# A change to a kernel

A Trainium2 kernel in raw Bass. Each change is traced through the code before it is run; then its result is given, and at the end why.

## The inputs

From the reference program:

~~~python
kernel_name = 'mk_vit_tower_d1_tok_img1024_r4_5d6909'
~~~

The reference program's inputs, by name, type and shape:

~~~text
x: float32 [16, 3, 96, 96]
L0_tok_W: float32 [768, 256]
L0_tok_b: float32 [256]
L0_tok_class_token: float32 [1, 1, 256]
L0_tok_pos_emb: float32 [1, 37, 256]
L0_attn_w_qkv: float32 [256, 768]
L0_attn_w_o: float32 [256, 256]
L0_ffn_w_queries: float32 [256, 256]
L0_ffn_keys: float32 [4, 128, 2, 32]
L0_ffn_down_embed: float32 [4096, 256]
L0_ffn_up_embed: float32 [4096, 256]
L0_ffn_w_gate: float32 [512, 256]
L0_ffn_w_up: float32 [512, 256]
L0_ffn_w_down: float32 [256, 512]
~~~

## The kernel

This version passes the check below. Parts that the changes do not touch are left out, as marked.

~~~python
import concourse.bass as bass
from concourse import mybir
from contextlib import ExitStack
F32 = mybir.dt.float32
F16 = mybir.dt.float16
F32R = mybir.dt.float32r
BF16 = mybir.dt.bfloat16
U32 = mybir.dt.uint32
ALU = mybir.AluOpType
ACT = mybir.ActivationFunctionType
AX = mybir.AxisListType
B, CIN, IMG, PATCH = 16, 3, 96, 16
SIDE = IMG // PATCH
D = 256
S = SIDE * SIDE + 1
T = B * S
KC_TOK = CIN * PATCH * PATCH // 128
KC_OPEN = 3
DC = D // 128
H, DK = 16, 16
QR = 32
RT = 128 // QR
HR = H // RT
PER = 111 // S
GROUPS = [(b, min(PER, B - b)) for b in range(0, B, PER)]
ROWS = PER * S
FULL = B // PER
LEFT = B - FULL * PER
PAIRS = H // 2
FH, NK, FN, TOPK = 4, 128, 32, 8
SLOTS = FH * TOPK
E = 4096
EX = E // NK
INTER = 512
IC = INTER // 128
Q = 4
QL = 2
TT = 32
TILES = -(-T // 128)
TP = TILES * 128
BANK = 512
HALF = T // 2
ACT_HEADS = (1, 2)
POOL_HEADS = (3,)
SEGS = [4, 4, 4, 4, 16]
ROUND = 8
RING = 4
FREE_FROM = EX - 1
GATED = 16
EXP_AT = 18
SPLITS = 4
EPS = 1e-5
WSCALE = float(2 ** 14)
NEG = -1e30
C_ID = 0
C_COS = C_ID + 128
C_SIN = C_COS + S
C_CAUSAL = C_SIN + S
C_HEAD = C_CAUSAL + S
C_PAR = C_HEAD + HR
C_IOTA = C_PAR + 2 * DK
C_QUAD = C_IOTA + 128
C_ALL = C_QUAD + QL
def valid(j):
    return min(TT, (T - j * 128) // Q)
def vit_tower(nc, patches, w_tok, pos_rows, add_rows, w_qkv, w_o, wq_t, keys_pairs, down_t, up_e,
              gate_t, up_t, wdown_t, consts, out):
    ctx = ExitStack()
    with ctx:
        def sb(name, shape, dt=F32):
            return ctx.enter_context(nc.sbuf_tensor(name, shape, dt))
        def sem(name):
            return ctx.enter_context(nc.semaphore(name))
        con = sb("con", [128, C_ALL])
        ident = con[:, C_ID:C_ID + 128]
        ident_h = sb("ident_h", [128, 128], BF16)
        causal_h = sb("causal_h", [128, S], BF16)
        slot_a_words = RING * 2 * QL * EX * ROUND // 2
        w_words = DC * D + 2 * FH // 2 * NK + 2 * TP
        late = sb("late", [128, max(slot_a_words, w_words)])
        A = late[:, 0:slot_a_words].bitcast(F16).rearrange("p (i c a x t) -> p i c a x t", i=RING, c=ROUND // 2, a=2 * QL, x=EX)
        w_at = [0]
        def late_part(*dims):
            width = dims[0] * dims[1]
            w_at[0] += width
            return late[:, w_at[0] - width:w_at[0]].rearrange("p (a b) -> p a b", a=dims[0])
        wqT = late_part(DC, D)
        keys2 = late_part(2, FH // 2 * NK)
        qT = late_part(2, TP)
        downT = sb("downT", [128, IC, D])
        ue = sb("ue", [128, EX, D])
        rows = sb("rows", [128, TILES * D])
        hnT = rows[:, 0:DC * T].rearrange("p (k t) -> p k t", k=DC)
        resid = rows[:, :].rearrange("p (j d) -> p j d", j=TILES)
        actT = sb("actT", [128, IC, T])
        de = sb("de", [128, 2, DC, 256])
        de_hi = sb("de_hi", [128, SPLITS, DC, 256], F32R)
        de_lo = sb("de_lo", [128, SPLITS, DC, 256], F32R)
        gate_hi = sb("gate_hi", [128, DC, INTER], F32R)
        gate_lo = sb("gate_lo", [128, DC, INTER], F32R)
        hn_hi = sb("hn_hi", [128, DC, T], F32R)
        hn_lo = sb("hn_lo", [128, DC, T], F32R)
        big_base = nc.sbuf_base
        big = sb("big", [128, EX * T])
        sil = big[:, :].rearrange("p (e t) -> p e t", e=EX)
        at = 0
        def part(width):
            nonlocal at
            at += width
            assert at <= EX * T
            return big[:, at - width:at]
        tok_words = KC_TOK * (T + D)
        early = part(max(tok_words, 2 * B * HR * S))
        patchT = early[:, 0:KC_TOK * T].rearrange("p (k t) -> p k t", k=KC_TOK)
        wtok = early[:, KC_TOK * T:tok_words].rearrange("p (k n) -> p k n", k=KC_TOK)
        kexp = early[:, 0:2 * B * HR * S].rearrange("p (a b h s) -> p a b h s", a=2, b=B, h=HR)
        slot_words = max(14 * D, RING * ROUND * 128 // 2)
        slots_base = nc.sbuf_base
        slots = sb("slots", [128, slot_words])
        slots_h = slots[:, :].bitcast(F16)
        R = slots_h[:, 0:RING * ROUND * 128].rearrange("p (i c y t) -> p i c y t", i=RING, c=ROUND // 2, y=128)
        patch_hi = nc.alloc_sbuf_tensor_at("patch_hi", [128, KC_TOK, T], F32R, offset=slots_base)
        up_raw = slots[:, 6 * D:10 * D].rearrange("p (k n) -> p k n", k=DC)
        gate_raw = slots[:, 10 * D:14 * D].rearrange("p (k n) -> p k n", k=DC)
        up_hi = nc.alloc_sbuf_tensor_at("up_hi", [128, DC, INTER], F32R, offset=slots_base + 4 * 2 * D)
        up_lo = nc.alloc_sbuf_tensor_at("up_lo", [128, DC, INTER], F32R, offset=slots_base + 4 * 10 * D)
        vT = slots[:, DC * T:3 * DC * T].rearrange("p (k b two s) -> p k b two s", k=DC, b=B, two=2)
        ue_flat = ue[:, :, :].rearrange("p e n -> p (e n)")
        qpad = ue_flat[:, 0:2 * PER * (FULL * ROWS + S)].rearrange("p (a x) -> p a x", a=2)
        vblk = ue_flat[:, 2 * PER * (FULL * ROWS + S):2 * PER * (FULL * ROWS + S) + B * D].rearrange("p (b c) -> p b c", b=B)
        patch_lo = nc.alloc_sbuf_tensor_at("patch_lo", [128, KC_TOK, T], F32R, offset=big_base)
        wtok_lo = nc.alloc_sbuf_tensor_at("wtok_lo", [128, KC_TOK, D], F32R, offset=big_base + 4 * KC_TOK * T)
        def wtok_hi(k):
            return (gate_hi, gate_lo)[k // 4][:, k % 4 // 2, k % 2 * D:(k % 2 + 1) * D]
        xnT = actT[:, :, :].rearrange("p c t -> p (c t)")[:, 0:DC * T].rearrange("p (k t) -> p k t", k=DC)
        wqkv = part(DC * 3 * D).rearrange("p (k n) -> p k n", k=DC)
        q_left = part(2 * LEFT * S).rearrange("p (a s) -> p a s", a=2)
        wo = part(DC * D).rearrange("p (k n) -> p k n", k=DC)
        posful = part(D)
        addend = part(D)
        h = part(len(GROUPS) * D).rearrange("p (g n) -> p g n", n=D)
        pr = part(2 * H * S).rearrange("p (g h s) -> p g h s", g=2, h=H)
        pT = part(2 * PAIRS * ROWS).rearrange("p (g c r) -> p g c r", g=2, c=PAIRS)
# ... lines 144 to 155 left out
        cand = sb("cand", [128, FH, TOPK, TOPK])
        best = sb("best", [128, TILES, FH, TOPK])
        besti = sb("besti", [128, FH, TOPK], U32)
        sel = sb("sel", [128, 2, FH, TOPK], U32)
# ... lines 160 to 163 left out
        over = sb("over", [128, FH, TOPK])
        ex = sb("ex", [128, TILES, FH, TOPK])
        den = sb("den", [128, TILES, FH])
        pack = sb("pack", [128, TILES, 4, SLOTS], F16)
        packT = sb("packT", [128, TILES, 4, TT], F16)
        eqx = sb("eqx", [128, ROUND // 2, EX, 2], F16)
        wsel = sb("wsel", [128, TILES, TT // 2, 2, QL, 2], F16)
        fin = xn
        sg = (slots[:, 6 * D:6 * D + T], rows[:, 0:T])
        kT = slots[:, 0:DC * T].rearrange("p (a t) -> p a t", a=DC)
        ps = ctx.enter_context(nc.psum_tensor("ps", [128, 8, 512], F32))
        def flat(bank, width):
            return ps[:, bank:bank + 2, :].rearrange("p a c -> p (a c)")[:, 0:width]
        def dense_bank(e):
            return 2 + 2 * (e % 2) if e < GATED else (2, 4, 0)[(e - GATED) % 3]
        def halves(tile):
            return tile.rearrange("p (a t) -> p a t", a=2)
        h_dram = nc.dram_tensor("h_scratch", (T, D), F32, kind="Internal").ap()
# ... lines 182 to 184 left out
        tok_hi, tok_lo = sem("tok_hi"), sem("tok_lo")
        ld_qkv, ld_wo, ld_nat, ld_ue = sem("ld_qkv"), sem("ld_wo"), sem("ld_nat"), sem("ld_ue")
        ld_de = [sem("ld_de0"), sem("ld_de1")]
        ld_res, st_h = sem("ld_res"), sem("st_h")
# ... lines 189 to 207 left out
        split_ready = sem("split_ready")
        pe_s, sil_ready = sem("pe_s"), sem("sil_ready")
        lg_ready, lg_exp, slots_ready = sem("lg_ready"), sem("lg_exp"), sem("slots_ready")
        pe_p, g_ready, pe_out, fin_ready = sem("pe_p"), sem("g_ready"), sem("pe_out"), sem("fin_ready")
        rounds = [(j, t0, min(ROUND, valid(j) - t0)) for j in range(TILES) for t0 in range(0, valid(j), ROUND)]
        NG = len(GROUPS)
        NG_BANKS = 6
        def load_experts(queue, e2, slot):
            queue.dma_start(de[:, slot, :, :],
                            down_t[:, e2 * 256:(e2 + 1) * 256].rearrange("(k p) n -> p k n", p=128)
                            ).then_inc(ld_de[slot], 16)
        block = ctx.enter_context(nc.Block())
        @block.sync
        def _(sp):
# ... lines 222 to 238 left out
            up_v = up_e.rearrange("(e p) n -> p e n", p=128)
            w = EX // 4
            def load_up(c):
                sp.wait_ge(pe_wo, NG)
                sp.dma_start(ue[:, c * w:(c + 1) * w, :], up_v[:, c * w:(c + 1) * w, :]).then_inc(ld_ue, 16)
            for e2 in range(2, EX // 2):
                sp.wait_ge(split_ready, 2 * (e2 - 1))
                load_experts(sp, e2, e2 % 2)
# ... lines 247 to 249 left out
            sp.wait_ge(st_h, 16 * NG)
            sp.wait_ge(pe_s, EX)
            sp.wait_ge(gu_done, IC)
            for j in range(TILES):
                r = Q * valid(j)
                sp.dma_start(resid[0:r, j, :], h_dram[j * 128:j * 128 + r, :]).then_inc(ld_res, 16)
            for j in range(TILES):
                r = Q * valid(j)
                sp.wait_ge(fin_ready, j + 1)
                sp.dma_start(out[j * 128:j * 128 + r, :], fin[0:r, j % 2, :]).then_inc(st_out[j % 2], 16)
            for i in range(2):
                sp.wait_ge(st_out[i], 16 * len(range(i, TILES, 2)))
        @block.gpsimd
        def _(pool):
            nc.gpsimd.memset(nhalf[:, :], -0.5).then_inc(pool_chain, 1)
            nc.gpsimd.memset(qpad, 0.0).then_inc(s_zero, 1)
            nc.gpsimd.memset(qT[:, :, (TILES - 1) * 128:TP], 0.0).then_inc(s_zero, 1)
            def rstd(i, gi):
                r = GROUPS[gi][1] * S
                pool.wait_ge(var_ready, i + 1)
                nc.gpsimd.tensor_scalar(veps[0:r, i % 2, :], mv[0:r, i % 2, 1:2], EPS, None, ALU.add).then_inc(pool_chain, 1)
                pool.wait_ge(pool_chain, i + 2)
                nc.gpsimd.tensor_tensor(rs[0:r, i % 2, :], veps[0:r, i % 2, :], nhalf[0:r, :], ALU.pow).then_inc(rstd_ready, 1)
# ... lines 273 to 280 left out
            def probabilities(gi):
                r = GROUPS[gi][1] * S
                pool.wait_ge(rden_ready, gi + 1)
                nc.gpsimd.tensor_tensor(pr[0:r, gi % 2], pr[0:r, gi % 2],
                                        red[0:r, 2 + gi % 2, :].unsqueeze(2).broadcast_to([r, H, S]),
                                        ALU.mult).then_inc(prob_ready, 1)
            for i in range(EX // 2):
                if i == 2:
                    probabilities(0)
# ... lines 290 to 301 left out
        def _(act):
# ... lines 303 to 315 left out
            def xn_copy(gi):
                b0, n = GROUPS[gi]
                act.wait_ge(pe_xn, gi + 1)
                r = n * S
                nc.scalar.copy(xnT[:, :, b0 * S:b0 * S + r],
                               ps[:, 6 + gi % 2, 0:2 * r].rearrange("p (k t) -> p k t", k=2)).then_inc(xnT_ready, 1)
            for gi in range(NG):
                xn_copy(gi)
            def gated_copy(u):
                if u == 0:
                    act.wait_ge(ld_gate, 16)
                if u == 2:
                    act.wait_ge(ld_upw, 16)
                src, dst = ((gate_raw, gate_hi), (up_raw, up_hi))[u // 2]
                nc.scalar.copy(dst[:, u % 2, :], src[:, u % 2, :]).then_inc(act_gated, 1)
            def spread(a):
                act.wait_ge(kT_ready, a + 1)
                for hh in ACT_HEADS:
                    nc.scalar.mul(kexp[:, a, :, hh, :], kT[:, a, :].rearrange("p (b s) -> p b s", s=S),
                                  con[:, C_HEAD + hh:C_HEAD + hh + 1]).then_inc(kexp_act, 1)
# ... lines 336 to 342 left out
            def values(u):
                act.wait_ge(pe_v, u + 1)
                for e in range(2):
                    nc.scalar.mul(
                        vblk[0:2 * S, 2 * u:2 * u + 2, :].rearrange("p b (c e d) -> p (b c) e d", e=2, d=DK)[:, :, e],
                        ps[0:2 * S, 4 + u % 4, :].rearrange("p (c e d) -> p c e d", e=2, d=DK)[:, :, e],
                        con[0:2 * S, C_PAR + e * DK:C_PAR + e * DK + 1]).then_inc(v_act, 1)
            def exponentials(gi):
                r = GROUPS[gi][1] * S
                act.wait_ge(sc_sub, gi + 1)
                nc.scalar.activation(pr[0:r, gi % 2], pr[0:r, gi % 2], ACT.Exp,
                                     scale=DK ** -0.5).then_inc(exp_done, 1)
            def hn_copy(gi):
                b0, n = GROUPS[gi]
                r = n * S
                act.wait_ge(pe_hn, gi + 1)
                for dst in (hnT, hn_hi):
                    nc.scalar.copy(dst[:, :, b0 * S:b0 * S + r],
                                   ps[:, 6, 256:256 + 2 * r].rearrange("p (k t) -> p k t", k=2)).then_inc(hnT_ready, 1)
# ... lines 362 to 394 left out
            for p in range(2):
                act.wait_ge(pe_q, p + 3)
                nc.scalar.copy(qT[:, p, BANK:TP].rearrange("p (q t) -> p q t", q=Q)[:, :, 0:valid(TILES - 1)],
                               ps[:, p, 0:T - BANK].rearrange("p (q t) -> p q t", q=Q)).then_inc(qT_ready, 1)
            e = 0
            act.wait_ge(st_h, 16 * NG)
            for j, seg in enumerate(SEGS):
                for i in range(seg):
                    if e == EXP_AT:
                        act.wait_ge(lg_ready, 1)
                        nc.scalar.activation(ex[:, 0:IC], ex[:, 0:IC], ACT.Exp).then_inc(lg_exp, 1)
                    act.wait_ge(pe_s, e + 1)
                    nc.scalar.activation(halves(sil[:, e, :]), ps[:, dense_bank(e):dense_bank(e) + 2, 0:HALF], ACT.Silu).then_inc(sil_ready, 1)
                    e += 1
                if j < IC:
                    act.wait_ge(pe_gate, j + 1)
                    if j >= 2:
                        act.wait_ge(gu_done, j - 1)
                    nc.scalar.activation(halves(sg[j % 2]), ps[:, 2:4, 0:HALF], ACT.Silu).then_inc(gate_act, 1)
            act.wait_ge(lg_ready, 2)
            nc.scalar.activation(ex[:, IC:TILES], ex[:, IC:TILES], ACT.Exp).then_inc(lg_exp, 1)
        @block.vector
        def _(dve):
            counts, newest = {}, []
            def chain(ins, then=dve_chain):
                counts[then] = counts.get(then, 0) + 1
                ins.then_inc(then, 1)
                newest[:] = [(then, counts[then])]
            def behind():
                dve.wait_ge(*newest[0])
            def moments(i, rows, src):
                behind()
                chain(nc.vector.bn_stats(stats[0:rows, :], src))
                behind()
                chain(nc.vector.bn_aggr(mv[0:rows, i % 2, :], stats[0:rows, :]), var_ready)
            def scaled(i, rows, src, dst, then):
                dve.wait_ge(rstd_ready, i + 1)
                behind()
                chain(nc.vector.tensor_scalar(dst, src, mv[0:rows, i % 2, 0:1], rs[0:rows, i % 2, :],
                                              ALU.subtract, ALU.mult), then)
# ... lines 435 to 443 left out
            def token_norm(gi):
                r = GROUPS[gi][1] * S
                if gi >= 2:
                    dve.wait_ge(pe_xn, gi - 1)
                scaled(gi, r, h[0:r, gi, :], xn[0:r, gi % 2, :], xn_ready)
# ... lines 449 to 459 left out
            def rotate(t):
                dve.wait_ge(pe_qk, t + 1)
                for i, (odd, table) in enumerate(((0, cosb), (1, sinb), (0, sinb), (1, cosb))):
                    src = ps[:, 4 * t + odd:4 * t + 4:2, 0:HALF].rearrange("p a (b s) -> p a b s", s=S)
                    behind()
                    chain(nc.vector.tensor_tensor(rot[:, i, :].rearrange("p (a b s) -> p a b s", a=2, s=S),
                                                  src, table, ALU.mult), rope_done if i == 3 else dve_chain)
                behind()
# ... lines 468 to 488 left out
            def values(u):
                dve.wait_ge(pe_v, u + 1)
                chain(nc.vector.tensor_tensor(
                    vblk[0:2 * S, 2 * u:2 * u + 2, :].rearrange("p b (c d) -> p (b c) d", d=2 * DK),
                    ps[0:2 * S, 4 + u % 4, :].rearrange("p (c d) -> p c d", d=2 * DK), par, ALU.mult), v_dve)
            def softmax_front(gi):
                r = GROUPS[gi][1] * S
                dve.wait_ge(pe_sc, gi + 1)
                if gi >= 2:
                    dve.wait_ge(pe_pT, gi - 1)
                sc = ps[0:r, 0:RT, 0:HR * S].rearrange("p a (h s) -> p a h s", s=S)
                behind()
                chain(nc.vector.tensor_reduce(red[0:r, 0, :].rearrange("p (a h) -> p a h", a=RT), sc, AX.X, ALU.max))
                behind()
                chain(nc.vector.tensor_tensor(pr[0:r, gi % 2].rearrange("p (a h) s -> p a h s", a=RT), sc,
                                              red[0:r, 0, :].rearrange("p (a h) -> p a h", a=RT).unsqueeze(3)
                                              .broadcast_to([r, RT, HR, S]), ALU.subtract), sc_sub)
            def softmax_back(gi):
                r = GROUPS[gi][1] * S
                dve.wait_ge(exp_done, gi + 1)
                behind()
                chain(nc.vector.tensor_reduce(red[0:r, 1, :], pr[0:r, gi % 2], AX.X, ALU.add))
                behind()
                if gi >= 2:
                    dve.wait_ge(prob_ready, gi - 1)
                chain(nc.vector.reciprocal(red[0:r, 2 + gi % 2, :], red[0:r, 1, :]), rden_ready)
            def hidden(gi):
                r = GROUPS[gi][1] * S
                dve.wait_ge(pe_wo, gi + 1)
                behind()
                chain(nc.vector.tensor_tensor(h[0:r, gi, :], ps[0:r, 7, 0:D], h[0:r, gi, :], ALU.add), h_ready)
                moments(NG + gi, r, h[0:r, gi, :])
            def hidden_norm(gi):
                r = GROUPS[gi][1] * S
                if gi >= 2:
                    dve.wait_ge(pe_hn, gi - 1)
                scaled(NG + gi, r, h[0:r, gi, :], xn[0:r, gi % 2, :], hn_ready)
            def gated_rest(u):
                dve.wait_ge(act_gated, u + 1)
                raw, hi, lo = ((gate_raw, gate_hi, gate_lo), (up_raw, up_hi, up_lo))[u // 2]
                behind()
                chain(nc.vector.tensor_tensor(lo[:, u % 2, :], raw[:, u % 2, :], hi[:, u % 2, :].bitcast(F32),
                                              ALU.subtract), gated_lo)
            values(0)
# ... lines 533 to 553 left out
            for groups in (range(NG - 1), range(NG - 1, NG)):
                dve.wait_ge(hnT_ready, 2 * (groups.stop))
                cols = slice(groups.start * ROWS, min(T, groups.stop * ROWS))
                chain(nc.vector.tensor_tensor(hn_lo[:, :, cols], hnT[:, :, cols], hn_hi[:, :, cols].bitcast(F32),
                                              ALU.subtract), hn_lo_ready)
            def by_pairs(row):
                return row.rearrange("p (c t) -> p c t", t=2)
            def build_slots(i):
                j, t0, w = rounds[i]
                c = w // 2
                if i == 0:
                    dve.wait_ge(pe_sim, IC + 1)
                    dve.wait_ge(pe_gu, IC)
                if i >= RING:
                    dve.wait_ge(pe_p, i - RING + 1)
                s_i = i % RING
                behind()
                chain(nc.vector.tensor_tensor(eqx[:, 0:c], iota_rep[:, 0:EX, :].unsqueeze(1).broadcast_to([128, c, EX, 2]),
                                              by_pairs(packT[:, j, 0, t0:t0 + w]).unsqueeze(2)
                                              .broadcast_to([128, c, EX, 2]), ALU.is_equal))
                chain(nc.vector.tensor_tensor(R[:, s_i, 0:c], iota_rep[:, :, :].unsqueeze(1).broadcast_to([128, c, 128, 2]),
                                              by_pairs(packT[:, j, 1, t0:t0 + w]).unsqueeze(2)
                                              .broadcast_to([128, c, 128, 2]), ALU.is_equal))
                behind()
                chain(nc.vector.tensor_tensor(
                    A[:, s_i, 0:c],
                    eqx[:, 0:c].unsqueeze(2).broadcast_to([128, c, 2 * QL, EX, 2]),
                    wsel[:, j, t0 // 2:t0 // 2 + c].rearrange("p c a q t -> p c (a q) t").unsqueeze(3)
                    .broadcast_to([128, c, 2 * QL, EX, 2]), ALU.mult), slots_ready)
            def best_keys(j, p):
                dve.wait_ge(pe_sim, j + 1)
                simv = ps[:, 6:8, p * 2 * NK:(p + 1) * 2 * NK].rearrange("p a (h k) -> p a h k", h=2)
                behind()
                for hh in range(FH):
                    chain(nc.vector.max(top[:, p, hh, :], simv[:, hh // 2, hh % 2]))
                behind()
                for hh in range(FH):
                    chain(nc.vector.max_index(topi[:, p, hh, :], top[:, p, hh, :], simv[:, hh // 2, hh % 2]),
                          sim_read if hh == FH - 1 else dve_chain)
            def best_pairs(j):
                behind()
                chain(nc.vector.tensor_copy(topf[:, :, :, :], topi[:, :, :, :].rearrange("p s h i -> p i (s h)").unsqueeze(3)
                                            .broadcast_to([128, TOPK, 2 * FH, 2])))
                chain(nc.vector.tensor_tensor(cand[:, :, :, :],
                                              top[:, 0].unsqueeze(3).broadcast_to([128, FH, TOPK, TOPK]),
                                              top[:, 1].unsqueeze(2).broadcast_to([128, FH, TOPK, TOPK]), ALU.add))
                behind()
                cf = cand[:, :, :, :].rearrange("p h i j -> p h (i j)")
                for hh in range(FH):
                    chain(nc.vector.max(best[:, j, hh, :], cf[:, hh, :]))
                behind()
                for hh in range(FH):
                    chain(nc.vector.max_index(besti[:, hh, :], best[:, j, hh, :], cf[:, hh, :]))
            def places(j):
                behind()
                chain(nc.vector.tensor_scalar(sel[:, 0], besti[:, :, :], 3, None, ALU.logical_shift_right))
                chain(nc.vector.tensor_scalar(sel[:, 1], besti[:, :, :], TOPK - 1, None, ALU.bitwise_and))
                behind()
                chain(nc.vector.tensor_copy(self_[:, :], sel[:, :, :, :].rearrange("p s h k -> p (s h k)")))
                behind()
                chain(nc.vector.tensor_tensor(oneh[:, :, :].rearrange("p i (c t) -> p i c t", t=2),
                                              by_pairs(self_[:, :]).unsqueeze(1)
                                              .broadcast_to([128, TOPK, FH * TOPK, 2]),
                                              iota_rep[:, 0:TOPK, :].unsqueeze(2)
                                              .broadcast_to([128, TOPK, FH * TOPK, 2]), ALU.is_equal))
                behind()
                one = oneh[:, :, :].rearrange("p i (g c t) -> p (i g) c t", g=2 * FH, t=2)
                chain(nc.vector.tensor_tensor(one, one, topf[:, :, :, :].rearrange("p i g t -> p (i g) t").unsqueeze(2)
                                              .broadcast_to([128, TOPK * 2 * FH, TOPK // 2, 2]), ALU.mult))
                behind()
                chain(nc.vector.tensor_reduce(pick[:, :, :, :].rearrange("p s h k -> p (s h k)"),
                                              oneh[:, :, :].rearrange("p i c -> p c i"), AX.X, ALU.add))
                behind()
                chain(nc.vector.tensor_scalar(over[:, :, :], pick[:, 0], float(EX), float(NK - 1), ALU.is_ge, ALU.mult))
                chain(nc.vector.tensor_scalar(pack[:, j, 0, :].rearrange("p (h k) -> p h k", h=FH), pick[:, 0],
                                              float(EX - 1), None, ALU.min))
                behind()
                chain(nc.vector.tensor_tensor(pack[:, j, 1, :].rearrange("p (h k) -> p h k", h=FH), pick[:, 1],
                                              over[:, :, :], ALU.max))
            def gated_product(j):
                dve.wait_ge(gate_act, j + 1)
                dve.wait_ge(pe_gu, j + 1)
                chain(nc.vector.scalar_tensor_tensor(halves(actT[:, j, :]), halves(sg[j % 2]), WSCALE,
                                                     ps[:, 0:2, 0:HALF], ALU.mult, ALU.mult), gu_done)
            def logits(lo, hi):
                behind()
                chain(nc.vector.tensor_tensor(ex[:, lo:hi], best[:, lo:hi],
                                              best[:, lo:hi, :, 0:1].broadcast_to([128, hi - lo, FH, TOPK]),
                                              ALU.subtract), lg_ready)
            own = con[:, C_QUAD:C_QUAD + QL].unsqueeze(1).unsqueeze(3).broadcast_to([128, TT // 2, QL, 2])
            def weights(lo, hi, n_exp):
                dve.wait_ge(lg_exp, n_exp)
                exf = ex[:, lo:hi].rearrange("p j h k -> p (j h) k")
                denf = den[:, lo:hi].rearrange("p j h -> p (j h)")
                behind()
                chain(nc.vector.tensor_reduce(denf, exf, AX.X, ALU.add))
                behind()
                chain(nc.vector.reciprocal(denf, denf))
                behind()
                chain(nc.vector.scalar_tensor_tensor(exf, exf, WSCALE,
                                                     denf.unsqueeze(2).broadcast_to([128, (hi - lo) * FH, TOPK]),
                                                     ALU.mult, ALU.mult))
                behind()
                wj = ex[:, lo:hi].rearrange("p j h k -> p j (h k)")
                chain(nc.vector.tensor_copy(pack[:, lo:hi, 2, :], wj))
                behind()
                chain(nc.vector.tensor_tensor(pack[:, lo:hi, 3, :], wj, pack[:, lo:hi, 2, :], ALU.subtract))
                behind()
                chain(nc.vector.transpose(packT[:, lo:hi].rearrange("p j a t -> p (j a t)"),
                                          pack[:, lo:hi].rearrange("p j a s -> p (j a s)")))
                behind()
                for j in range(lo, hi):
                    for a in range(2):
                        chain(nc.vector.tensor_tensor(wsel[:, j, :, a], own,
                                                      by_pairs(packT[:, j, 2 + a, :]).unsqueeze(2)
                                                      .broadcast_to([128, TT // 2, QL, 2]), ALU.mult))
            for j in range(IC):
                best_keys(j, 0)
                best_keys(j, 1)
                best_pairs(j)
                if j == IC - 1:
                    logits(0, IC)
                places(j)
                gated_product(j)
            best_keys(IC, 0)
            best_keys(IC, 1)
            weights(0, IC, 1)
            for i in range(RING):
                build_slots(i)
            best_pairs(IC)
            logits(IC, TILES)
            dve.wait_ge(sil_ready, EX)
            n_p = 0
            def finish(j):
                v = valid(j)
                dve.wait_ge(pe_out, j + 1)
                if j == 0:
                    dve.wait_ge(ld_res, 16 * TILES)
                if j >= 2:
                    dve.wait_ge(st_out[j % 2], 16 * (j // 2))
                chain(nc.vector.scalar_tensor_tensor(fin[0:Q * v, j % 2, :], ps[0:Q * v, 4 + j % 2, 0:D],
                                                     1.0 / WSCALE, resid[0:Q * v, j, :], ALU.mult, ALU.add),
                      fin_ready)
            for i, (j, t0, w) in enumerate(rounds):
                dve.wait_ge(pe_p, i + 1)
                half = ps[:, 2 * (i % 2):2 * (i % 2) + 2, 0:QL * EX * w]
                pv = half.rearrange("p i (t l e) -> p i l e t", e=EX, l=QL)
                dst = sil[:, :, j * 128:j * 128 + Q * valid(j)].rearrange("p e (i l t) -> p i l e t", i=Q // QL, l=QL)
                dst = dst[:, :, :, :, t0:t0 + w]
                behind()
                chain(nc.vector.tensor_tensor(dst, pv, dst, ALU.mult), g_ready)
                if i == RING - 1:
                    for ahead in range(RING, 2 * RING):
                        build_slots(ahead)
                elif RING < i < len(rounds) - RING + 1:
                    build_slots(i + RING - 1)
                if i == 9:
                    places(IC)
                elif i == 11:
                    weights(IC, TILES, 2)
                if t0 + w == valid(j) and j >= 1:
                    finish(j - 1)
            finish(TILES - 1)
        @block.tensor
        def _(pe):
            mm, tr = nc.tensor.matmul, nc.tensor.transpose
            def rows_T(gi, ready, bank, done, col=0):
                r = GROUPS[gi][1] * S
                pe.wait_ge(ready, gi + 1)
                for k in range(DC):
                    last = tr(ps[:, bank, col + k * r:col + (k + 1) * r], xn[0:r, gi % 2, k * 128:(k + 1) * 128],
                              ident[0:r, 0:r])
                last.then_inc(done, 1)
            def embed(gi, k):
                b0, n = GROUPS[gi]
                r = n * S
                own = slice(b0 * S, b0 * S + r)
                parts = ((patch_hi, wtok_hi(k)), (patch_hi, wtok_lo[:, k, :]), (patch_lo, wtok_hi(k)))
                for m, (cells, w) in enumerate(parts):
                    last = mm(ps[0:r, gi, 0:D], cells[:, k, own], w, start=(k == 0 and m == 0),
                              stop=(k == KC_TOK - 1 and m == 2))
                return last
            def tokens_T(gi):
                if gi >= 2:
                    pe.wait_ge(xnT_ready, gi - 1)
                rows_T(gi, xn_ready, 6 + gi % 2, pe_xn)
            for k in range(KC_OPEN):
                pe.wait_ge(tok_lo, 2 * (k + 1))
                for gi in range(NG):
                    embed(gi, k)
            pe.wait_ge(tok_lo, 2 * KC_TOK)
            for gi in range(NG):
                for k in range(KC_OPEN, KC_TOK):
                    last = embed(gi, k)
                last.then_inc(pe_emb, 1)
            pe.wait_ge(ld_con, 16)
            for gi in range(3):
                tokens_T(gi)
            def rope_input(t, a, odd):
                base = (D, 0)[t]
                for k in range(DC):
                    last = mm(ps[:, 4 * t + 2 * a + odd, 0:HALF], wqkv[:, k, base + odd:base + D:2],
                              xnT[:, k, a * HALF:(a + 1) * HALF], start=(k == 0), stop=(k == DC - 1))
                return last
            pe.wait_ge(ld_qkv, 16)
            pe.wait_ge(xnT_ready, 3)
            for odd in range(2):
                rope_input(0, 0, odd)
            tokens_T(3)
            tokens_T(4)
            pe.wait_ge(xn_ready, NG)
            rope_input(1, 0, 0)
            tokens_T(5)
            rope_input(1, 0, 1)
            pe.wait_ge(xnT_ready, NG)
            rope_input(0, 1, 0)
            rope_input(0, 1, 1).then_inc(pe_qk, 1)
            rope_input(1, 1, 0)
            rope_input(1, 1, 1).then_inc(pe_qk, 1)
            pe.wait_ge(rope_done, 1)
            for c in range(DC):
                for a in range(2):
                    for k in range(DC):
                        last = mm(ps[:, 2 * c + a, 0:HALF], wqkv[:, k, 2 * D + c * 128:2 * D + (c + 1) * 128],
                                  xnT[:, k, a * HALF:(a + 1) * HALF], start=(k == 0), stop=(k == DC - 1))
                last.then_inc(pe_vT, 1)
            def values(u):
                for i in range(2):
                    b = 2 * u + i
                    for c in range(DC):
                        last = tr(ps[0:2 * S, 4 + u % 4, i * D + c * 128:i * D + (c + 1) * 128],
                                  vT[:, c, b, :, :].rearrange("p two s -> p (two s)"), ident)
                last.then_inc(pe_v, 1)
            def scores(gi):
                b0, n = GROUPS[gi]
                r = n * S
                if gi >= 1:
                    pe.wait_ge(sc_sub, gi)
                for i in range(RT):
                    mm(ps[0:r, i, 0:HR * S], ident_h[0:r, 0:r],
                       causal_h[0:r, :].unsqueeze(1).broadcast_to([r, HR, S]), start=True, stop=False)
                for b in range(n):
                    w0 = (b * FULL + gi) * ROWS
                    for a in range(2):
                        for i in range(RT):
                            own = slice(QR * i, QR * (i + 1))
                            last = mm(ps[0:r, i, 0:HR * S],
                                      qpad[own, a, w0:w0 + r] if gi < FULL else q_left[own, a, :],
                                      kexp[own, a, b0 + b].rearrange("p h s -> p (h s)"),
                                      start=False, stop=(a == 1 and b == n - 1))
                last.then_inc(pe_sc, 1)
            def probs_T(gi):
                r = GROUPS[gi][1] * S
                pe.wait_ge(prob_ready, gi + 1)
                if gi >= 1:
                    pe.wait_ge(pT_ready, gi)
                for c in range(PAIRS):
                    last = tr(ps[0:2 * S, 4 + c // 4, (c % 4) * r:(c % 4 + 1) * r],
                              pr[0:r, gi % 2, 2 * c:2 * c + 2, :].rearrange("p h s -> p (h s)"), ident[0:r, 0:r])
                last.then_inc(pe_pT, 1)
            def attend(gi):
# ... lines 815 to 818 left out
                for i in range(n):
                    for c in range(PAIRS):
                        p0 = 32 * (c % 4)
                        col = 128 * (c // 4) + i * S
                        last = mm(ps[p0:p0 + 32, 6, col:col + S],
                                  vblk[0:2 * S, b0 + i, 32 * c:32 * c + 32],
                                  pT[0:2 * S, gi % 2, c, i * S:(i + 1) * S], start=True, stop=True,
                                  tile_position=(0, p0))
                last.then_inc(pe_o, 1)
            def hidden_T(gi):
                pe.wait_ge(hnT_ready, 2 * gi)
                rows_T(gi, hn_ready, 6, pe_hn, 256)
            def project(gi):
                r = GROUPS[gi][1] * S
                pe.wait_ge(oT_ready, gi + 1)
                if gi >= 1:
                    pe.wait_ge(h_ready, gi)
                for k in range(DC):
                    last = mm(ps[0:r, 7, 0:D], oT[:, gi % 2, k, 0:r], wo[:, k, :], start=(k == 0),
                              stop=(k == DC - 1))
                last.then_inc(pe_wo, 1)
# ... lines 840 to 843 left out
            pe.wait_ge(q_ready, 4)
            pe.wait_ge(kexp_dve, 2 * (HR - len(ACT_HEADS) - len(POOL_HEADS)))
            pe.wait_ge(kexp_pool, 2 * len(POOL_HEADS))
            pe.wait_ge(kexp_act, 2 * len(ACT_HEADS))
            pe.wait_ge(s_const, 3)
            scores(0)
            pe.wait_ge(v_dve, 1)
            values(4)
            pe.wait_ge(v_act, 2)
            values(5)
            pe.wait_ge(v_dve, 2)
            values(6)
            pe.wait_ge(v_act, 4)
            values(7)
            scores(1)
            pe.wait_ge(v_dve, B // 4)
            pe.wait_ge(v_act, B // 2)
            pe.wait_ge(ld_wo, 16)
            def queries(a):
                cols = (slice(0, BANK), slice(BANK, T))[a]
                for p in range(2):
                    for k in range(DC):
                        last = mm(ps[:, 2 + p - 2 * a, 0:cols.stop - cols.start], wqT[:, k, p * 128:(p + 1) * 128],
                                  hnT[:, k, cols], start=(k == 0), stop=(k == DC - 1))
                    last.then_inc(pe_q, 1)
            for gi in range(NG):
                probs_T(gi)
                if gi >= 2:
                    hidden_T(gi - 2)
                if gi + 2 < NG:
                    scores(gi + 2)
                attend(gi)
                project(gi)
            hidden_T(NG - 2)
            pe.wait_ge(hnT_ready, 2 * (NG - 1))
            pe.wait_ge(ld_nat, 16 * 2)
            queries(0)
            hidden_T(NG - 1)
            pe.wait_ge(hnT_ready, 2 * NG)
            queries(1)
            def sims(j):
                if j >= 1:
                    pe.wait_ge(sim_read, 2 * j)
                for p in range(2):
                    for i in range(2):
                        own = slice(2 * FN * i, 2 * FN * (i + 1))
                        last = mm(ps[:, 6 + i, p * 2 * NK:(p + 1) * 2 * NK],
                                  qT[own, p, j * 128:(j + 1) * 128], keys2[own, p, :], start=True, stop=True)
                last.then_inc(pe_sim, 1)
            pe.wait_ge(qT_ready, 2)
            def gated(bank, w, c, done):
                hi, lo = w
                for a in range(2):
                    parts = [(wt, src, k) for k in range(DC) for wt, src in ((hi, hn_hi), (hi, hn_lo), (lo, hn_hi))]
                    for n, (wt, src, k) in enumerate(parts):
                        last = mm(ps[:, bank + a, 0:HALF], wt[:, k, c * 128:(c + 1) * 128],
                                  src[:, k, a * HALF:(a + 1) * HALF], start=(n == 0), stop=(n == len(parts) - 1))
                last.then_inc(done, 1)
            pe.wait_ge(hn_lo_ready, 2)
            e = 0
            for j, seg in enumerate(SEGS):
                for i in range(seg):
                    if j >= 1 and i == 0:
                        pe.wait_ge(gate_act, j)
                    if e == GATED + 2:
                        pe.wait_ge(gu_done, IC)
                    if e % 2 == 0:
                        pe.wait_ge(split_ready, 2 * (e // 2 + 1))
                    if e >= 2:
                        pe.wait_ge(sil_ready, e - 1 if e < GATED + 3 else e - 2)
                    if e == 1:
                        pe.wait_ge(qT_ready, 4)
                    for a in range(2):
                        parts = [(half, src, k) for k in range(DC)
                                 for half, src in ((de_hi, hn_hi), (de_hi, hn_lo), (de_lo, hn_hi))]
                        own = slice(128 * (e % 2), 128 * (e % 2) + 128)
                        for n, (half, src, k) in enumerate(parts):
                            last = mm(ps[:, dense_bank(e) + a, 0:HALF], half[:, (e // 2) % SPLITS, k, own],
                                      src[:, k, a * HALF:(a + 1) * HALF], start=(n == 0), stop=(n == len(parts) - 1))
                    last.then_inc(pe_s, 1)
                    if e == 1:
                        sims(0)
                    e += 1
                if j < IC:
                    pe.wait_ge(sil_ready, e - 1)
                    if j == 0:
                        pe.wait_ge(gated_lo, 2 * DC)
                    gated(2, (gate_hi, gate_lo), j, pe_gate)
                    if j >= 1:
                        pe.wait_ge(gu_done, j)
                    gated(0, (up_hi, up_lo), j, pe_gu)
                if j + 1 < TILES:
                    sims(j + 1)
            n_p = 0
            def opened(j):
                if j == 0:
                    pe.wait_ge(sil_ready, EX)
                    pe.wait_ge(ld_ue, 16 * 4)
                    pe.wait_ge(ld_down, 16)
                if j >= 2:
                    pe.wait_ge(fin_ready, j - 1)
                for c in range(IC):
                    mm(ps[0:Q * valid(j), 4 + j % 2, 0:D], actT[:, c, j * 128:j * 128 + Q * valid(j)], downT[:, c, :],
                       start=(c == 0), stop=False)
            def experts(j, lo, hi, n_g):
                v = valid(j)
                acc = ps[0:Q * v, 4 + j % 2, 0:D]
                if lo == 0:
                    pe.wait_ge(g_ready, n_g)
                for e in range(lo, hi):
                    last = mm(acc, sil[:, e, j * 128:j * 128 + Q * v], ue[:, e, :], start=False, stop=(e == EX - 1))
                if hi == EX:
                    last.then_inc(pe_out, 1)
            for j in range(TILES):
                n_g, done = n_p, 0
                n_r = -(-valid(j) // ROUND)
                for i in range(n_r):
                    if j >= 1 and i == 0:
                        opened(j - 1)
                    w = min(ROUND, valid(j) - i * ROUND)
                    pe.wait_ge(slots_ready, n_p + 1)
                    if n_p < 2:
                        pe.wait_ge(sil_ready, FREE_FROM + n_p)
                    if n_p >= 2:
                        pe.wait_ge(g_ready, n_p - 1)
                    for t in range(w):
                        for a in range(2):
                            for i2 in range(Q // QL):
                                own = slice(QL * SLOTS * i2, QL * SLOTS * (i2 + 1))
                                last = mm(ps[:, 2 * (n_p % 2) + i2, QL * EX * t:QL * EX * (t + 1)],
                                          R[own, n_p % RING, t // 2, :, t % 2],
                                          A[own, n_p % RING, t // 2, QL * a:QL * (a + 1), :, t % 2]
                                          .rearrange("p q x -> p (q x)"),
                                          start=(a == 0), stop=(a == 1))
                    last.then_inc(pe_p, 1)
                    n_p += 1
                    if j >= 1:
                        hi = EX * (i + 1) // n_r
                        experts(j - 1, done, hi, n_g)
                        done = hi
            opened(TILES - 1)
            experts(TILES - 1, 0, EX, n_p)
def constants():
    import numpy as np
    c = np.zeros((128, C_ALL), np.float32)
    c[:, C_ID:C_ID + 128] = np.eye(128)
    half = DK // 2
    freq = (1.0 / np.float32(10000.0) ** (np.arange(half, dtype=np.float32) / half)).astype(np.float32)
    ang = (np.arange(S, dtype=np.float32)[None, :] * freq[:, None]).astype(np.float32)
    pair = np.arange(128) % half
    c[:, C_COS:C_COS + S] = np.cos(ang)[pair]
    c[:, C_SIN:C_SIN + S] = np.sin(ang)[pair]
    row = np.arange(128) % S
    c[:, C_CAUSAL:C_CAUSAL + S] = np.where(np.arange(S)[None, :] <= row[:, None], 0.0, NEG)
    c[:, C_HEAD:C_HEAD + HR] = np.arange(HR)[None, :] == (np.arange(128) % QR // half)[:, None]
    c[:, C_PAR:C_PAR + 2 * DK] = (np.arange(2 * DK) // DK)[None, :] == (np.arange(128) // S)[:, None]
    c[:, C_IOTA:C_IOTA + 128] = np.arange(128)[None, :]
    c[:, C_QUAD:C_QUAD + QL] = np.arange(QL)[None, :] == (np.arange(128) // SLOTS % QL)[:, None]
    return c
def layouts(x, w_tok, b_tok, cls_tok, pos, w_qkv, w_o, w_queries, keys, down_e, up_e, w_gate, w_up, w_down):
    import numpy as np
    cells = x.reshape(B, CIN, SIDE, PATCH, SIDE, PATCH).transpose(1, 3, 5, 0, 2, 4).reshape(CIN * PATCH * PATCH, B, S - 1)
    patches = np.zeros((CIN * PATCH * PATCH, B, S), x.dtype)
    patches[:, :, 1:] = cells
    pos_rows = np.zeros((128, D), x.dtype)
    add_rows = np.zeros((128, D), x.dtype)
    pos_rows[0:ROWS] = np.tile(pos[0], (PER, 1))
    add_rows[0:ROWS] = b_tok[None, :]
    add_rows[0:ROWS:S] = cls_tok[0]
    keys_pairs = np.zeros((2, FH, FN, 2, NK), x.dtype)
    for hh in range(FH):
        keys_pairs[:, hh, :, hh % 2, :] = keys[hh].transpose(1, 2, 0)
    return {"patches": patches.reshape(CIN * PATCH * PATCH, T), "w_tok": w_tok, "pos_rows": pos_rows,
            "add_rows": add_rows, "w_qkv": w_qkv, "w_o": w_o, "wq_t": w_queries.T,
            "keys_pairs": keys_pairs.reshape(2, FH * FN, 2 * NK), "down_t": down_e.T, "up_e": up_e,
            "gate_t": w_gate.T, "up_t": w_up.T, "wdown_t": w_down.T}
_INS = ["x", "L0_tok_W", "L0_tok_b", "L0_tok_class_token", "L0_tok_pos_emb", "L0_attn_w_qkv", "L0_attn_w_o",
        "L0_ffn_w_queries", "L0_ffn_keys", "L0_ffn_down_embed", "L0_ffn_up_embed", "L0_ffn_w_gate",
        "L0_ffn_w_up", "L0_ffn_w_down"]
def kernel(**inputs):
    import numpy as _np
    import concourse.bacc as _bacc
    from concourse.bass_utils import run_bass_kernel_spmd as _run
    nc = _bacc.Bacc("TRN2", target_bir_lowering=False, num_devices=1)
    arrays, args = {}, []
    for name, a in layouts(*(_np.asarray(inputs[n]) for n in _INS)).items():
        a = _np.ascontiguousarray(a)
        arrays[f"in_{name}"] = a
        args.append(nc.dram_tensor(f"in_{name}", a.shape, mybir.dt.from_np(a.dtype), kind="ExternalInput").ap())
    c = constants()
    arrays["in_consts"] = c
    args.append(nc.dram_tensor("in_consts", c.shape, F32, kind="ExternalInput").ap())
    out = nc.dram_tensor("out_0", (T, D), F32, kind="ExternalOutput").ap()
    vit_tower(nc, *args, out)
    r = _run(nc, [arrays], core_ids=[0])
    return r.results[0]["out_0"].reshape(B, S, D)
~~~

## The check

Each version is built for the chip and then run in the instruction-level simulator with its race detector on. The run must end, and the outputs must be finite and agree with the reference within bounds. A version can fail by a data race, a semaphore race, a deadlock, NaN or inf, wrong values, a read of memory that it has not written, or a refusal by the build. The simulator fills memory that was never written with NaN and refuses most reads of bytes that still belong to an earlier tile.

## Change 1, to the kernel above

~~~diff
--- before.py
+++ after.py
@@ -44,11 +44,12 @@
 POOL_HEADS = (3,)
 SEGS = [4, 4, 4, 4, 16]
 ROUND = 8
-RING = 4
-FREE_FROM = EX - 1
+RING = 5
+ROUND_BANKS = (0, 6, 2)
 GATED = 16
 EXP_AT = 18
 SPLITS = 4
+FIRST = TT // ROUND
 EPS = 1e-5
 WSCALE = float(2 ** 14)
 NEG = -1e30
@@ -682,6 +683,7 @@
                 build_slots(i)
             best_pairs(IC)
             logits(IC, TILES)
+            places(IC)
             dve.wait_ge(sil_ready, EX)
             n_p = 0
             def finish(j):
@@ -696,20 +698,19 @@
                       fin_ready)
             for i, (j, t0, w) in enumerate(rounds):
                 dve.wait_ge(pe_p, i + 1)
-                half = ps[:, 2 * (i % 2):2 * (i % 2) + 2, 0:QL * EX * w]
+                bank = ROUND_BANKS[i % 3]
+                half = ps[:, bank:bank + 2, 0:QL * EX * w]
                 pv = half.rearrange("p i (t l e) -> p i l e t", e=EX, l=QL)
                 dst = sil[:, :, j * 128:j * 128 + Q * valid(j)].rearrange("p e (i l t) -> p i l e t", i=Q // QL, l=QL)
                 dst = dst[:, :, :, :, t0:t0 + w]
                 behind()
                 chain(nc.vector.tensor_tensor(dst, pv, dst, ALU.mult), g_ready)
-                if i == RING - 1:
-                    for ahead in range(RING, 2 * RING):
+                if i == FIRST - 1:
+                    for ahead in range(RING, FIRST + RING - 2):
                         build_slots(ahead)
-                elif RING < i < len(rounds) - RING + 1:
+                elif FIRST <= i < len(rounds) - RING + 1:
                     build_slots(i + RING - 1)
                 if i == 9:
-                    places(IC)
-                elif i == 11:
                     weights(IC, TILES, 2)
                 if t0 + w == valid(j) and j >= 1:
                     finish(j - 1)
@@ -934,11 +935,8 @@
                     gated(0, (up_hi, up_lo), j, pe_gu)
                 if j + 1 < TILES:
                     sims(j + 1)
-            n_p = 0
             def opened(j):
                 if j == 0:
-                    pe.wait_ge(sil_ready, EX)
-                    pe.wait_ge(ld_ue, 16 * 4)
                     pe.wait_ge(ld_down, 16)
                 if j >= 2:
                     pe.wait_ge(fin_ready, j - 1)
@@ -949,38 +947,53 @@
                 v = valid(j)
                 acc = ps[0:Q * v, 4 + j % 2, 0:D]
                 if lo == 0:
+                    if j == 0:
+                        pe.wait_ge(ld_ue, 16 * 4)
                     pe.wait_ge(g_ready, n_g)
                 for e in range(lo, hi):
                     last = mm(acc, sil[:, e, j * 128:j * 128 + Q * v], ue[:, e, :], start=False, stop=(e == EX - 1))
                 if hi == EX:
                     last.then_inc(pe_out, 1)
-            for j in range(TILES):
-                n_g, done = n_p, 0
-                n_r = -(-valid(j) // ROUND)
+            def one_hot(n):
+                w = rounds[n][2]
+                bank = ROUND_BANKS[n % 3]
+                pe.wait_ge(slots_ready, n + 1)
+                if n == 0:
+                    pe.wait_ge(sil_ready, EX - 1)
+                if n == 2:
+                    pe.wait_ge(sil_ready, EX)
+                if n >= 3:
+                    pe.wait_ge(g_ready, n - 2)
+                for t in range(w):
+                    for a in range(2):
+                        for i in range(Q // QL):
+                            own = slice(QL * SLOTS * i, QL * SLOTS * (i + 1))
+                            last = mm(ps[:, bank + i, QL * EX * t:QL * EX * (t + 1)],
+                                      R[own, n % RING, t // 2, :, t % 2],
+                                      A[own, n % RING, t // 2, QL * a:QL * (a + 1), :, t % 2]
+                                      .rearrange("p q x -> p (q x)"),
+                                      start=(a == 0), stop=(a == 1))
+                last.then_inc(pe_p, 1)
+            for n in range(3):
+                one_hot(n)
+            opened(0)
+            one_hot(3)
+            opened(1)
+            share = EX // FIRST
+            experts(0, 0, share, FIRST)
+            one_hot(FIRST)
+            for i in range(1, FIRST):
+                one_hot(FIRST + i)
+                experts(0, share * i, share * (i + 1), FIRST)
+            n_p = 2 * FIRST
+            for j in range(2, TILES):
+                n_g, n_r = n_p, -(-valid(j) // ROUND)
+                if j >= 3:
+                    opened(j - 1)
                 for i in range(n_r):
-                    if j >= 1 and i == 0:
-                        opened(j - 1)
-                    w = min(ROUND, valid(j) - i * ROUND)
-                    pe.wait_ge(slots_ready, n_p + 1)
-                    if n_p < 2:
-                        pe.wait_ge(sil_ready, FREE_FROM + n_p)
-                    if n_p >= 2:
-                        pe.wait_ge(g_ready, n_p - 1)
-                    for t in range(w):
-                        for a in range(2):
-                            for i2 in range(Q // QL):
-                                own = slice(QL * SLOTS * i2, QL * SLOTS * (i2 + 1))
-                                last = mm(ps[:, 2 * (n_p % 2) + i2, QL * EX * t:QL * EX * (t + 1)],
-                                          R[own, n_p % RING, t // 2, :, t % 2],
-                                          A[own, n_p % RING, t // 2, QL * a:QL * (a + 1), :, t % 2]
-                                          .rearrange("p q x -> p (q x)"),
-                                          start=(a == 0), stop=(a == 1))
-                    last.then_inc(pe_p, 1)
+                    one_hot(n_p)
                     n_p += 1
-                    if j >= 1:
-                        hi = EX * (i + 1) // n_r
-                        experts(j - 1, done, hi, n_g)
-                        done = hi
+                    experts(j - 1, EX * i // n_r, EX * (i + 1) // n_r, n_g)
             opened(TILES - 1)
             experts(TILES - 1, 0, EX, n_p)
 def constants():
~~~

### Trace

1. The hunks, in order.
 - Constants: `RING` 4 to 5, `ROUND_BANKS = (0, 6, 2)`, `FIRST = TT // ROUND` = 4, and `FREE_FROM` goes. `RING` resizes `late`/`A` and `R`.
 - Vector: `places(IC)` moves up to just after `logits(IC, TILES)`, and `weights(IC, TILES, 2)` moves from i == 11 to i == 9.
 - Vector round loop: PSUM pair from `ROUND_BANKS[i % 3]`; new bounds for the two `build_slots` branches (`slots_ready`, `pe_p`).
 - Tensor: `opened(0)` loses the `sil_ready` and `ld_ue` waits; `experts(0, 0, ..)` gains `ld_ue`.
 - Tensor: a new `one_hot(n)`, a hand-written order for rounds 0 to 7, then a loop over j = 2..4. Touches `slots_ready`, `g_ready`, `sil_ready`, `pe_p`, banks 0-7.

2. Numbers. S = 37, T = 592, TILES = 5. `valid(j)` is 32 for j = 0..3 and (592-512)/4 = 20 for j = 4. `rounds` has 4·4 + 3 = 19 entries, indices 0..18, the last with w = 4. A full round fills 2·32·8 = 512 fp32 columns in each of two banks, one whole bank per half, which fits the bank size.

3. Space and aliasing. `slot_a_words` = 5·2·2·32·8/2 = 2560, against `w_words` = 512 + 512 + 1280 = 2304, so `late` grows by 256 words, 1 KiB. The total cannot be formed because allocations are left out. `R` takes 5·8·128/2 = 2560 words, inside `slots` (3584). It now covers words 2048..2560, formerly free of `R`: the end of `sg[0]` (1536..2128) and of `up_raw`, besides parts of the earlier `patch_hi` and `vT`. `build_slots(0)` waits `pe_sim` 5 and `pe_gu` 4, and `gated_product(2)`, the last reader of `sg[0]`, is earlier on Vector with `behind()` waits between. `up_lo` starts at word 2560, just past `R`. The aliasing closes.

4. Do the three PSUM pairs collide with earlier users? `dense_bank(30)` is (2,4,0)[14 % 3] = 0, `dense_bank(31)` is 2, `dense_bank(29)` is 4. Round 0 on banks 0-1 waits `sil_ready` 31, covering e = 30. Round 2 on banks 2-3 waits `sil_ready` 32, covering e = 31. Round 1 on banks 6-7 follows the reads of `best_keys(IC, ..)`; those precede `weights(0, IC, 1)`, which opens with `behind()`, and `slots_ready` 2 comes after it. Round 3 returns to banks 0-1 after `g_ready` 1, and in general `pe.wait_ge(g_ready, n - 2)` covers the read of round n-3. The Trainium skill makes a same-bank access by two engines an error, so these waits matter, and each one holds.

5. The accumulator banks 4 and 5. `opened(0)` and `opened(1)` come after `one_hot(2)`, whose `sil_ready` 32 covers e = 29's Silu read. `actT` is complete through `gu_done` 4, waited at e == 18. `opened(2)` waits `fin_ready` 1 before reusing bank 4. `ld_ue` is waited before the first `ue` read. The removed waits are therefore replaced.

6. Is the moved `places(IC)` early or late? It reads `besti` from `best_pairs(IC)` just above and writes `pack[:, 4, 0..1]`. `weights(IC, TILES, 2)` at i = 9 transposes them; the builds for tile 4 are rounds 16..18, made at i = 12..14. That order holds.

7. Which rounds does Vector build? The opening loop `for i in range(RING): build_slots(i)` gives 0, 1, 2, 3, 4, so `slots_ready` = 5. At i = 3, `range(RING, FIRST + RING - 2)` = range(5, 7) gives 5 and 6, so `slots_ready` = 7. At i = 4, `elif FIRST <= i < len(rounds) - RING + 1` is 4 <= 4 < 15 and builds i + RING - 1 = 8. The last qualifying trip, i = 14, builds 18. Is round 7 built anywhere? Trips 0..2 satisfy neither branch; 4..14 yield 8..18. Round 7 is never built.
 For comparison, the old code: i = 3 built range(4, 8), and i = 5..15 built 8..18, so 19 builds in all. The new code makes 5 + 2 + 11 = 18.

8. Consequence at round 7. `one_hot(7)` waits `slots_ready` 8, which the build of round 8 satisfies (at i = 4, after `pe_p` 5). It then reads slot 7 % 5 = 2, still holding round 2's one-hots and weights. Those bytes are written and ordered; the next writer of slot 2 is round 12, which waits `pe_p` 8. So this is no race and no NaN, but the products for tile 1, t0 = 24 are wrong, silently.

9. Middle trips. From then on, build b leaves `slots_ready` at b, so `one_hot(n)`, waiting n + 1, needs build n + 1. That is made on Vector trip n - 3, which needs `pe_p` n - 2, already issued. For n = 8: build 9 on trip 5, needing `pe_p` 6. No cycle arises here. `experts(1, ..)` waits `g_ready` 8, and trip 7 needs only `pe_p` 8. `finish(0)` on trip 7 waits `pe_out` 1, raised by `experts(0, 24, 32, 4)` right after `one_hot(7)`. These run through.

10. The last trip. For j = 4, n_p runs 16, 17, 18. `one_hot(17)` waits `slots_ready` 18, reached by the build of round 18 on trip 14. `one_hot(18)` waits `slots_ready` 19. Only `build_slots` increments that semaphore in the printed code, 18 times. Vector goes on to i = 18 and waits `pe_p` 19, which only `one_hot(18)` gives. Both engines wait for ever, and Sync waits for the later `fin_ready` counts.

11. Weighing. The stale slot at round 7 gives wrong values, but outputs are compared only when the run ends. The missing nineteenth increment stops Tensor and Vector on every schedule. No earlier race was found in banks, slots or accumulators, and the added 1 KiB is small. The forecast is a hang at the last round.

Verdict before the run: it deadlocks (chance of passing: 2 in 100).

### Result

The version deadlocked.

~~~text
DeadlockException: Deadlock detected!
simulate(): machine quiescent with 5 timeline(s) still parked — deadlock:
  Core 0: PE is stuck at I-3225 (EventSemaphore, just before kernel.py:971): slots_ready (Sem181) is 18 and must be >= 19. Everything found on this core that adds to it has run; DVE I-1259 (TensorTensor, kernel.py:579) is the last in program order.
  Core 0: SP is stuck at I-138 (DMACopy, kernel.py:260): fin_ready (Sem185) is 3 and must be >= 4. DVE I-1277 (TensorScalarPtr, kernel.py:696) would add 1, but comes 3 instructions after I-1273, where DVE is stuck; 1 more instruction would add to it.
  Core 0: DVE is stuck at I-1273 (EventSemaphore, just before kernel.py:707): pe_p (Sem182) is 18 and must be >= 19. PE I-3241 (Matmult, kernel.py:971) would add 1, but comes 16 instructions after I-3225, where PE is stuck.
  Core 0: ACT is stuck at I-3297 (EventSemaphore, just after kernel.py:416): barrier_Pool_Activation_PE_DVE_SP_release (Sem97) is 0 and must be >= 1. PL I-3306 (EventSemaphore) would add 4, but comes 1 instruction after I-3305, where PL is stuck.
  Core 0: PL is stuck at I-3305 (EventSemaphore, just after kernel.py:300): barrier_Pool_Activation_PE_DVE_SP_gather (Sem96) is 1 and must be >= 4. PE I-3298 (Drain, just after kernel.py:954) would add 1, but comes 65 instructions after I-3225, where PE is stuck; 2 more instructions would add to it.
~~~

## Trying a fix

Step 7 found this fault and step 10 its end: `range(RING, FIRST + RING - 2)` never builds round 7, so `slots_ready` stays at 18 against PE's 19, and DVE waits for `pe_p` 19. The repair must supply round 7's build before round 8's, which also cures step 8's stale slot.

~~~diff
--- before.py
+++ after.py
@@ -707,5 +707,5 @@
                 chain(nc.vector.tensor_tensor(dst, pv, dst, ALU.mult), g_ready)
                 if i == FIRST - 1:
-                    for ahead in range(RING, FIRST + RING - 2):
+                    for ahead in range(RING, FIRST + RING - 1):
                         build_slots(ahead)
                 elif FIRST <= i < len(rounds) - RING + 1:
~~~

The range becomes 5, 6, 7, so the builds number 5 + 3 + 11 = 19 and `slots_ready` n + 1 again means that round n is built. Build 7 needs `pe_p` 3, while trip 3 has already waited for 4, so no cycle is added. Slot 2 is free by then. Space is unchanged. The remaining risk is a race in left-out lines or a value fault hidden by the hang; the printed bank and accumulator waits hold. Chance of passing: 93 in 100.

The patched version passed the check.

The run confirms that all 19 rounds end and that the values agree; the patched version was not run on a chip. The patch cures the fault and gives up nothing of the change: the ring of 5, the three bank pairs and the new order stay. The printed code shows no second place to mend. Each hunk was run only together with the others, so none is proven alone.

## Why change 1 failed

The opening loop and the look-ahead branches must together build each round once, and `pe.wait_ge(slots_ready, n + 1)` counts builds without naming them. The rule comes from the code's counts. Before the change, `range(RING, 2 * RING)` ended at 7 and trip 5 resumed with 8, so a count also named its round. A chip would be harmed too (not run): the Trainium skill, under debugging hangs, names an unsatisfiable semaphore wait as a usual cause.

The trace in hindsight. The forecast of a hang was right, by the right cause. Step 7 decided it, and step 10 carried it to the final waits.

Step 4 says that `weights(0, IC, 1)` "opens with `behind()`". Its first line is `dve.wait_ge(lg_exp, n_exp)`; `behind()` comes later, before the first instruction. It also puts the bank rule too broadly: by the Trainium skill, two engines collide in PSUM only when they access the same bank and quadrant at the same time. Neither point has an effect on the verdict.

The failing run got past the middle trips, as step 9 held. The stale slot of step 8 follows from the code, but its wrong values were not observed, since that run never ended; the patched version builds round 7 and its outputs agree. Step 3 formed no space total because allocations are left out; both versions were built and run.

To carry over. When a ring's depth or its look-ahead bounds change, list the indices that the opening loop and each branch build and check that they cover every round once, with no gap where one hands over to the next. A counting semaphore can be met by the build of a later round and hide the gap until the last wait.
